# A change to a kernel

A Trainium2 kernel in raw Bass. Each change is traced through the code before it is run; then its result is given, and at the end why.

## The inputs

The reference program's inputs, by name, type and shape:

~~~text
dense_ctx: float32 [1024, 16]
ids: int32 [1024, 32]
tbl_0: float32 [12500, 16]
tbl_1: float32 [12500, 16]
tbl_2: float32 [12500, 16]
tbl_3: float32 [12500, 16]
tbl_4: float32 [125000, 16]
tbl_5: float32 [1000, 16]
tbl_6: float32 [1000, 16]
tbl_7: float32 [12500, 16]
tbl_8: float32 [125000, 16]
tbl_9: float32 [125000, 16]
tbl_10: float32 [1250, 16]
tbl_11: float32 [1000, 16]
tbl_12: float32 [1250, 16]
tbl_13: float32 [125000, 16]
tbl_14: float32 [1000, 16]
tbl_15: float32 [1000, 16]
tbl_16: float32 [1250, 16]
tbl_17: float32 [1000, 16]
tbl_18: float32 [1000, 16]
tbl_19: float32 [125000, 16]
tbl_20: float32 [1250, 16]
tbl_21: float32 [1250, 16]
tbl_22: float32 [1250, 16]
tbl_23: float32 [1250, 16]
tbl_24: float32 [1000, 16]
tbl_25: float32 [125000, 16]
tbl_26: float32 [1250, 16]
tbl_27: float32 [125000, 16]
tbl_28: float32 [1250, 16]
tbl_29: float32 [1250, 16]
tbl_30: float32 [12500, 16]
tbl_31: float32 [1000, 16]
W_top1: float32 [272, 512]
b_top1: float32 [512]
W_top2: float32 [512, 256]
b_top2: float32 [256]
W_top3: float32 [256, 1]
L0_rec_W0: float32 [128, 1024]
L0_rec_b0: float32 [128]
L0_rec_W1: float32 [128, 2048]
L0_rec_b1: float32 [128]
L0_rec_W2: float32 [128, 2048]
L0_rec_b2: float32 [128]
~~~

## The kernel

This version passes the check below.

~~~python
import concourse.bass as bass
from concourse import mybir
from contextlib import ExitStack
FIELDS = 32
EMBED = 16
BATCH = 1024
MAPS = 128
HALF = MAPS // 2
GROUPS = 4
SAMPLES = 32
CHUNKS = BATCH // SAMPLES
COLS = SAMPLES * EMBED
PER_GROUP = SAMPLES // GROUPS
TILES = FIELDS * HALF // 128
BLOCK = 4
BLOCKS = TILES // BLOCK
PAIR = 2
PAIRS = TILES // PAIR
SHIFTS = [[0, 8, 12, 16], [8, 16, 20, 24], [4, 20, 24, 28], [12, 28, 0, 4]]
MID = BLOCK
MIDQ = FIELDS
MIDN = FIELDS // 2
ROWS = 2 * FIELDS
DENSE = 16
HID1, HID2 = 512, 256
TOP_LOADS = 7
KIND = ["P", "W", "D", "P", "W", "D", "P", "W"]
ORDER = {k: [g for g in range(PAIRS) if KIND[g] == k] for k in "WPD"}
MAKE = [0, 1, 2, 3, 4, ("low", 2), 5, 6, 7, ("low", 5)]
USE = [1, 0, 4, 2, 3, 7, 5, 6]
SPLIT = [g for g in range(PAIRS) if KIND[g] != "W"]
L0_PAIRS = 2
NW, NP, ND = (len(ORDER[k]) for k in "WPD")
WRING, PRING, DRING = 4, 3, 2
W_CHUNK = 2 * NW + L0_PAIRS
assert W_CHUNK % WRING == 0 and 2 * NP % PRING == 0 and 2 * ND % DRING == 0
def shift(k, quarter):
    return SHIFTS[quarter][k // BLOCK] + k % BLOCK
def is_last(c):
    return isinstance(c, int) and c == CHUNKS - 1
def whole0(c, g):
    return g if isinstance(c, int) and c == 0 else L0_PAIRS + W_CHUNK * (c - 1) + NW + g
def number(layer, c, g):
    kind, j = KIND[g], ORDER[KIND[g]].index(g)
    if kind == "W":
        before = 0 if layer == 1 else NW + (0 if is_last(c) else L0_PAIRS)
        return L0_PAIRS + W_CHUNK * c + before + j
    n = NP if kind == "P" else ND
    return 2 * n * c + (layer - 1) * n + j
def slot0(c, g):
    return (g if isinstance(c, int) and c == 0 else L0_PAIRS + NW + g) % WRING
def slot(layer, c, g):
    kind = KIND[g]
    at_zero = number(layer, CHUNKS - 1 if is_last(c) else 0, g)
    return at_zero % {"W": WRING, "P": PRING, "D": DRING}[kind]
def wait(eng, semaphore, count):
    if not (isinstance(count, int) and count < 1):
        eng.wait_ge(semaphore, count)
def dlrm_tower(nc, tables, ids, field_base, dense_t, w0a, w0b, w0ma, w0mb,
               w1_whole, w1_split, w2_whole, w2_split,
               bias0, bias1, bias2, wt1, bt1, wt2, bt2, wt3, out):
    fp32 = mybir.dt.float32
    fp32r = mybir.dt.float32r
    i32 = mybir.dt.int32
    ALU = mybir.AluOpType
    ACT = mybir.ActivationFunctionType
    AX = mybir.AxisListType
    ctx = ExitStack()
    with ctx:
        def sb(name, shape, dt=fp32):
            return ctx.enter_context(nc.sbuf_tensor(name, shape, dt))
        def sem(name):
            return ctx.enter_context(nc.semaphore(name))
        scratch = nc.dram_tensor("x_scratch", [CHUNKS, ROWS, COLS], fp32, kind="Internal")
        ids_sb = sb("ids_sb", [128, CHUNKS * PER_GROUP], i32)
        base_sb = sb("base_sb", [128, 1])
        rows_sb = sb("rows_sb", [128, CHUNKS * PER_GROUP], i32)
        rows_now = [sb(f"rows_now{s}", [128, PER_GROUP], i32) for s in range(2)]
        gathered = [sb(f"gathered{s}", [128, PER_GROUP * EMBED]) for s in range(2)]
        xsh = [sb(f"xsh{s}", [128, TILES, COLS]) for s in range(2)]
        xall = [sb(f"xall{s}", [128, COLS]) for s in range(2)]
        whole = [sb(f"whole{s}", [128, PAIR, COLS]) for s in range(WRING)]
        pfull = sb("pfull", [128, PRING, PAIR, COLS])
        phigh = [sb(f"phigh{s}", [128, PAIR, COLS], fp32r) for s in range(PRING)]
        plow = [sb(f"plow{s}", [128, PAIR, COLS], fp32r) for s in range(PRING)]
        dhigh = [sb(f"dhigh{s}", [128, PAIR, COLS], fp32r) for s in range(DRING)]
        dlow = [sb(f"dlow{s}", [128, PAIR, COLS], fp32r) for s in range(DRING)]
        zmid = sb("zmid", [128, COLS])
        kept01 = [sb(f"kept01{s}", [128, COLS]) for s in range(2)]
        kept2 = [sb(f"kept2{s}", [128, COLS]) for s in range(2)]
        pool01 = sb("pool01", [128, BATCH])
        pool2 = sb("pool2", [128, BATCH])
        w0ma_sb = sb("w0ma_sb", [128, MAPS])
        w0mb_sb = sb("w0mb_sb", [128, MAPS])
        w0 = sb("w0", [128, BLOCK, MAPS])
        w0m = sb("w0m", [128, MAPS])
        ww = {n: sb(f"w{n}_whole", [128, PAIR * NW, MAPS]) for n in (1, 2)}
        wh = {n: sb(f"w{n}_high", [128, PAIR * len(SPLIT), MAPS], fp32r) for n in (1, 2)}
        wl = {n: sb(f"w{n}_low", [128, PAIR * len(SPLIT), MAPS], fp32r) for n in (1, 2)}
        bias = [sb(f"bias{n}_sb", [128, 1]) for n in range(3)]
        wt1_sb = sb("wt1_sb", [128, 2, HID1])
        wt1d_sb = sb("wt1d_sb", [DENSE, HID1])
        dense_sb = sb("dense_sb", [DENSE, BATCH])
        bt1_sb = sb("bt1_sb", [128, HID1 // 128])
        wt2_sb = sb("wt2_sb", [128, HID1 // 128, HID2])
        bt2_sb = sb("bt2_sb", [128, HID2 // 128])
        wt3_sb = sb("wt3_sb", [128, HID2 // 128])
        hid1 = xsh[0][:, 0:HID1 // 128 * 2, :].rearrange("p (m h) n -> p m (h n)", h=2)
        hid2 = xsh[1][:, 0:HID2 // 128 * 2, :].rearrange("p (m h) n -> p m (h n)", h=2)
        flat = pfull[:, :, :, :].rearrange("p s t n -> p (s t n)")
        n_split = PAIR * len(SPLIT) * MAPS
        wraw = {n: flat[:, (n - 1) * n_split:n * n_split].rearrange("p (t m) -> p t m", m=MAPS)
                for n in (1, 2)}
        w0a_sb = whole[2][:, 0, :].rearrange("p (t m) -> p t m", m=MAPS)
        w0b_sb = whole[2][:, 1, :].rearrange("p (t m) -> p t m", m=MAPS)
        y_sb = whole[3][0:1, :, :].rearrange("p t n -> p (t n)")
        banks = ctx.enter_context(nc.psum_tensor("banks", [128, 8, COLS], fp32))
        y0, y1, y2 = (banks[:, n, :] for n in range(3))
        h1, h2 = (banks[:, n, :] for n in range(3, 5))
        xps = banks[:, 5, :]
        dfull = banks[:, 6:8, :]
        ids_loaded = sem("ids_loaded")
        rows_ready = sem("rows_ready")
        rows_staged = sem("rows_staged")
        gather_done = [sem(f"gather_done{s}") for s in range(2)]
        scratch_written = [sem(f"scratch_written{s}") for s in range(2)]
        xall_loaded = [sem(f"xall_loaded{s}") for s in range(2)]
        xsh_loaded = [[sem(f"xsh_loaded{s}_{b}") for b in range(BLOCKS)] for s in range(2)]
        w0_loaded = sem("w0_loaded")
        w12_loaded = sem("w12_loaded")
        bias_loaded = sem("bias_loaded")
        top_loaded = sem("top_loaded")
        w0_ready = sem("w0_ready")
        weights_staged = sem("weights_staged")
        high_weights = sem("high_weights")
        low_weights = sem("low_weights")
        xps_ready = sem("xps_ready")
        made = {k: sem(f"made_{k}") for k in "WPD"}
        high = {k: sem(f"high_{k}") for k in "PD"}
        low = {k: sem(f"low_{k}") for k in "PD"}
        used = {k: sem(f"used_{k}") for k in "WPD"}
        mid_ready = sem("mid_ready")
        y0_ready = sem("y0_ready")
        h1_ready = sem("h1_ready")
        h2_ready = sem("h2_ready")
        kept0_ready = sem("kept0_ready")
        kept1_ready = sem("kept1_ready")
        kept2_ready = sem("kept2_ready")
        pooled01 = sem("pooled01")
        pooled2 = sem("pooled2")
        hid1_psum = sem("hid1_psum")
        hid1_ready = sem("hid1_ready")
        hid2_psum = sem("hid2_psum")
        hid2_ready = sem("hid2_ready")
        y_psum = sem("y_psum")
        y_ready = sem("y_ready")
        y_stored = sem("y_stored")
        def shifted_rows(first, tiles):
            return bass.AP(tensor=scratch, offset=first * COLS,
                           ap=[[ROWS * COLS, CHUNKS], [COLS, FIELDS], [COLS, tiles], [1, COLS]])
        block = ctx.enter_context(nc.Block())
        def both_copies(j):
            return bass.AP(tensor=scratch, offset=j * PER_GROUP * EMBED,
                           ap=[[ROWS * COLS, CHUNKS], [COLS, FIELDS], [FIELDS * COLS, 2],
                               [1, PER_GROUP * EMBED]])
        def out_ready(eng, layer, c):
            g = USE[-1]
            eng.wait_ge(used[KIND[g]], number(layer, c, g) + 1)
        @block.sync
        def _(sp):
            sp.dma_start(ids_sb[:, :], ids).then_inc(ids_loaded, 16)
            sp.dma_start(base_sb[:, :], field_base).then_inc(ids_loaded, 16)
            def feed(c, s, i, first=False):
                sp.wait_ge(gather_done[s], 16 * PER_GROUP * (i + 1))
                for j in range(GROUPS):
                    sp.dma_start(
                        both_copies(j)[c],
                        gathered[s][j * FIELDS:(j + 1) * FIELDS, :].unsqueeze(1)
                        .to_broadcast([FIELDS, 2, PER_GROUP * EMBED]),
                    ).then_inc(scratch_written[s], 16)
                sp.wait_ge(scratch_written[s], 16 * GROUPS * (i + 1))
                for b in range(BLOCKS):
                    if not first:
                        g = b * BLOCK // PAIR + 1
                        sp.wait_ge(made[KIND[g]], number(2, c - 2, g) + 1)
                    for q in range(GROUPS):
                        sp.dma_start(
                            xsh[s][q * FIELDS:(q + 1) * FIELDS, b * BLOCK:(b + 1) * BLOCK, :],
                            shifted_rows(SHIFTS[q][b], BLOCK)[c],
                        ).then_inc(xsh_loaded[s][b], 16)
                    if b == 0:
                        for j in range(GROUPS):
                            sp.dma_start(xall[s][j * FIELDS:(j + 1) * FIELDS, :],
                                         scratch[c, 0:FIELDS, :]).then_inc(xall_loaded[s], 16)
            for s in range(2):
                feed(s, s, 0, first=True)
            with sp.Fori(1, CHUNKS // 2) as i:
                for s in range(2):
                    feed(2 * i + s, s, i)
            sp.wait_ge(y_ready, 2)
            sp.dma_start(out.rearrange("b one -> one b"), y_sb).then_inc(y_stored, 16)
            sp.wait_ge(y_stored, 16)
        @block.gpsimd
        def _(pool):
            def stage_rows(c, s):
                nc.gpsimd.tensor_copy(rows_now[s][:, :], rows_sb[:, bass.ds(c * PER_GROUP, PER_GROUP)]
                                      ).then_inc(rows_staged, 1)
                pool.wait_ge(rows_staged, 1)
                pool.sem_inc(rows_staged, -1)
            def gather(s, n):
                pool.indirect_dma_start(
                    out=gathered[s][:, n * EMBED:(n + 1) * EMBED], out_offset=None,
                    in_=tables,
                    in_offset=bass.IndirectOffsetOnAxis(ap=rows_now[s][:, n:n + 1], axis=0),
                ).then_inc(gather_done[s], 16)
            def take_low(layer, c, g):
                n, k = number(layer, c, g), slot(layer, c, g)
                pool.wait_ge(high["P"], n + 1)
                wait(pool, used["P"], n - PRING + 1)
                nc.gpsimd.tensor_tensor(plow[k][:, :, :], pfull[:, k, :, :], phigh[k][:, :, :],
                                        ALU.subtract).then_inc(low["P"], 1)
            half = PER_GROUP // 2
            share = [half * (j + 1) // NP - half * j // NP for j in range(NP)]
            def free_buffer(s, i):
                pool.wait_ge(scratch_written[s], 16 * GROUPS * (i + 1))
            def chunk(c, s, i):
                for layer, ahead, first in ((1, 2, half), (2, 3, 0)):
                    gathers = not (isinstance(c, int) and c + ahead >= CHUNKS)
                    to = s if ahead == 2 else 1 - s
                    if gathers and first == 0:
                        free_buffer(to, i + s)
                        stage_rows(c + ahead, to)
                    n = first
                    for j, g in enumerate(ORDER["P"]):
                        take_low(layer, c, g)
                        for _ in range(share[j] if gathers else 0):
                            gather(to, n)
                            n += 1
            pool.wait_ge(rows_ready, 1)
            for s in range(2):
                stage_rows(s, s)
                for n in range(PER_GROUP):
                    gather(s, n)
            free_buffer(0, 0)
            stage_rows(2, 0)
            for n in range(half):
                gather(0, n)
            for s in range(2):
                chunk(s, s, 0)
            with pool.Fori(1, CHUNKS // 2 - 2) as i:
                for s in range(2):
                    chunk(2 * i + s, s, i)
            for c in range(CHUNKS - 4, CHUNKS):
                chunk(c, c % 2, c // 2)
        @block.scalar
        def _(act):
            act.dma_start(w0a_sb, w0a).then_inc(w0_loaded, 16)
            act.dma_start(w0b_sb, w0b).then_inc(w0_loaded, 16)
            act.dma_start(w0ma_sb[MIDQ:MIDQ + MIDN, :], w0ma).then_inc(w0_loaded, 16)
            act.dma_start(w0mb_sb[MIDQ:MIDQ + MIDN, :], w0mb).then_inc(w0_loaded, 16)
            for n, b in enumerate((bias0, bias1, bias2)):
                act.dma_start(bias[n][:, :], b).then_inc(bias_loaded, 16)
            for n, w in ((1, w1_split), (2, w2_split)):
                act.dma_start(wraw[n], w).then_inc(weights_staged, 16)
            for n, w in ((1, w1_whole), (2, w2_whole)):
                act.dma_start(ww[n][:, :, :], w).then_inc(w12_loaded, 16)
            act.wait_ge(weights_staged, 2 * 16)
            for n in (1, 2):
                nc.scalar.copy(wh[n][:, :, :], wraw[n]).then_inc(high_weights, 1)
            top = [(wt1_sb[:, :, :], wt1[0:2 * 128, :].rearrange("(t p) n -> p t n", p=128)),
                   (wt1d_sb[:, :], wt1[2 * 128:2 * 128 + DENSE, :]),
                   (dense_sb[:, :], dense_t), (bt1_sb[:, :], bt1),
                   (wt2_sb[:, :, :], wt2.rearrange("(t p) n -> p t n", p=128)),
                   (bt2_sb[:, :], bt2), (wt3_sb[:, :], wt3)]
            act.wait_ge(bias_loaded, 3 * 16)
            def relu(dst, src, b):
                return nc.scalar.activation(dst, src, ACT.Relu, bias=b)
            def copy_x(c, s, i):
                act.wait_ge(xall_loaded[s], 16 * GROUPS * (i + 1))
                wait(act, mid_ready, c)
                nc.scalar.copy(xps, xall[s][:, :]).then_inc(xps_ready, 1)
            def take_high(layer, c, g):
                kind, n, k = KIND[g], number(layer, c, g), slot(layer, c, g)
                full = pfull[:, k, :, :] if kind == "P" else dfull
                act.wait_ge(made[kind], n + 1)
                wait(act, used[kind], n - (PRING if kind == "P" else DRING) + 1)
                nc.scalar.copy((phigh if kind == "P" else dhigh)[k][:, :, :], full
                               ).then_inc(high[kind], 1)
            def after_layer0(c, s):
                act.wait_ge(y0_ready, c + 1)
                if not (isinstance(c, int) and c == 0):
                    g = PAIRS - 1
                    act.wait_ge(made[KIND[g]], number(1, c - 1, g) + 1)
                relu(h1[0:HALF, :], y0[HALF:MAPS, :], bias[0][HALF:MAPS, :])
                relu(h1[HALF:MAPS, :], y0[HALF:MAPS, :], bias[0][HALF:MAPS, :]).then_inc(h1_ready, 1)
                wait(act, pooled01, c - 1)
                relu(kept01[s][0:HALF, :], y0[0:HALF, :], bias[0][0:HALF, :]).then_inc(kept0_ready, 1)
            def after_layer2(c, s):
                out_ready(act, 2, c)
                wait(act, pooled2, c - 1)
                relu(kept2[s][:, :], y2, bias[2][:, :]).then_inc(kept2_ready, 1)
            def chunk(c, s, i, first=False, last=False):
                for g in SPLIT[:3]:
                    take_high(1, c, g)
                if not first:
                    after_layer2(c - 1, 1 - s)
                take_high(1, c, SPLIT[3])
                if not last:
                    copy_x(c + 1, 1 - s, i + s)
                take_high(1, c, SPLIT[4])
                out_ready(act, 1, c)
                relu(h2[0:HALF, :], y1[0:HALF, :], bias[1][0:HALF, :])
                relu(h2[HALF:MAPS, :], y1[0:HALF, :], bias[1][0:HALF, :]).then_inc(h2_ready, 1)
                take_high(2, c, SPLIT[0])
                relu(kept01[s][HALF:MAPS, :], y1[HALF:MAPS, :], bias[1][HALF:MAPS, :]
                     ).then_inc(kept1_ready, 1)
                for g in SPLIT[1:3]:
                    take_high(2, c, g)
                if not last:
                    after_layer0(c + 1, 1 - s)
                for g in SPLIT[3:]:
                    take_high(2, c, g)
            copy_x(0, 0, 0)
            after_layer0(0, 0)
            for s in range(2):
                chunk(s, s, 0, first=s == 0)
            for dst, src in top:
                act.dma_start(dst, src).then_inc(top_loaded, 16)
            with act.Fori(1, CHUNKS // 2 - 1) as i:
                for s in range(2):
                    chunk(2 * i + s, s, i)
            for s in range(2):
                chunk(CHUNKS - 2 + s, s, CHUNKS // 2 - 1, last=s == 1)
            after_layer2(CHUNKS - 1, 1)
            act.wait_ge(top_loaded, TOP_LOADS * 16)
            for n in range(2):
                for m in range(HID1 // 128):
                    act.wait_ge(hid1_psum, n * (HID1 // 128) + m + 1)
                    relu(hid1[:, m, n * COLS:(n + 1) * COLS], banks[:, n * 4 + m, :],
                         bt1_sb[:, m:m + 1]).then_inc(hid1_ready, 1)
            for n in range(2):
                for m in range(HID2 // 128):
                    act.wait_ge(hid2_psum, n * (HID2 // 128) + m + 1)
                    relu(hid2[:, m, n * COLS:(n + 1) * COLS], banks[:, n * 2 + m, :],
                         bt2_sb[:, m:m + 1]).then_inc(hid2_ready, 1)
            for n in range(2):
                act.wait_ge(y_psum, n + 1)
                nc.scalar.copy(y_sb[:, n * COLS:(n + 1) * COLS], banks[0:1, 4 + n, :]).then_inc(y_ready, 1)
        @block.vector
        def _(dve):
            dve.wait_ge(ids_loaded, 2 * 16)
            nc.vector.tensor_scalar(rows_sb[:, :], ids_sb[:, :], base_sb[:, 0:1], None,
                                    ALU.add).then_inc(rows_ready, 1)
            dve.wait_ge(w0_loaded, 4 * 16)
            nc.vector.tensor_copy(w0[0:FIELDS, 0, :], w0a_sb[0:FIELDS, 0, :]).then_inc(w0_ready, 1)
            for q in range(1, GROUPS):
                part = slice(q * FIELDS, (q + 1) * FIELDS)
                nc.vector.tensor_tensor(w0[part, 0, :], w0a_sb[part, 0, :], w0b_sb[part, 0, :],
                                        ALU.add).then_inc(w0_ready, 1)
            nc.vector.tensor_tensor(w0[:, 1:BLOCK, :], w0a_sb[:, 1:BLOCK, :], w0b_sb[:, 1:BLOCK, :],
                                    ALU.add).then_inc(w0_ready, 1)
            mid = slice(MIDQ, MIDQ + MIDN)
            nc.vector.tensor_tensor(w0m[mid, :], w0ma_sb[mid, :], w0mb_sb[mid, :],
                                    ALU.add).then_inc(w0_ready, 1)
            for n in (1, 2):
                dve.wait_ge(high_weights, n)
                nc.vector.tensor_tensor(wl[n][:, :, :], wraw[n], wh[n][:, :, :],
                                        ALU.subtract).then_inc(low_weights, 1)
            def twice(t):
                return t.unsqueeze(1).to_broadcast([128, PAIR, COLS])
            def make(layer, c, s, g):
                kind, n, k = KIND[g], number(layer, c, g), slot(layer, c, g)
                if kind == "W":
                    wait(dve, used["W"], n - WRING + 1)
                    dst = whole[k][:, :, :]
                elif kind == "P":
                    wait(dve, low["P"], n - PRING + 1)
                    dst = pfull[:, k, :, :]
                else:
                    wait(dve, low["D"], n)
                    dst = dfull
                nc.vector.tensor_tensor(dst, xsh[s][:, g * PAIR:(g + 1) * PAIR, :],
                                        twice(h1 if layer == 1 else h2), ALU.mult
                                        ).then_inc(made[kind], 1)
            def take_low(layer, c, g):
                n, k = number(layer, c, g), slot(layer, c, g)
                dve.wait_ge(high["D"], n + 1)
                wait(dve, used["D"], n - DRING + 1)
                nc.vector.tensor_tensor(dlow[k][:, :, :], dfull, dhigh[k][:, :, :],
                                        ALU.subtract).then_inc(low["D"], 1)
            def layer0(c, s, i):
                dve.wait_ge(xps_ready, c + 1)
                dve.wait_ge(xsh_loaded[s][0], 16 * GROUPS * (i + 1))
                for g in range(L0_PAIRS):
                    n = whole0(c, g)
                    wait(dve, used["W"], n - WRING + 1)
                    nc.vector.tensor_tensor(whole[slot0(c, g)][:, :, :],
                                            xsh[s][:, g * PAIR:(g + 1) * PAIR, :], twice(xps),
                                            ALU.mult).then_inc(made["W"], 1)
                dve.wait_ge(xsh_loaded[s][MID // BLOCK], 16 * GROUPS * (i + 1))
                wait(dve, y0_ready, c)
                nc.vector.tensor_tensor(zmid[mid, :], xsh[s][mid, MID, :], xps[mid, :],
                                        ALU.mult).then_inc(mid_ready, 1)
            def pool_kept2(c, s):
                dve.wait_ge(kept2_ready, c + 1)
                nc.vector.tensor_reduce(pool2[:, bass.ds(c * SAMPLES, SAMPLES)],
                                        kept2[s][:, :].rearrange("p (b e) -> p b e", e=EMBED),
                                        axis=AX.X, op=ALU.add).then_inc(pooled2, 1)
            def pool_kept01(c, s):
                dve.wait_ge(kept0_ready, c + 1)
                dve.wait_ge(kept1_ready, c + 1)
                nc.vector.tensor_reduce(pool01[:, bass.ds(c * SAMPLES, SAMPLES)],
                                        kept01[s][:, :].rearrange("p (b e) -> p b e", e=EMBED),
                                        axis=AX.X, op=ALU.add).then_inc(pooled01, 1)
            def chunk(c, s, i, first=False, last=False):
                for layer, h_ready in ((1, h1_ready), (2, h2_ready)):
                    dve.wait_ge(h_ready, c + 1)
                    for step in MAKE:
                        if isinstance(step, tuple):
                            take_low(layer, c, step[1])
                            if layer == 1 and step == MAKE[5] and not first:
                                pool_kept2(c - 1, 1 - s)
                            continue
                        if layer == 1 and step % (BLOCK // PAIR) == 0:
                            dve.wait_ge(xsh_loaded[s][step * PAIR // BLOCK], 16 * GROUPS * (i + 1))
                        make(layer, c, s, step)
                    if layer == 1 and not last:
                        layer0(c + 1, 1 - s, i + s)
                pool_kept01(c, s)
            layer0(0, 0, 0)
            for s in range(2):
                chunk(s, s, 0, first=s == 0)
            with dve.Fori(1, CHUNKS // 2 - 1) as i:
                for s in range(2):
                    chunk(2 * i + s, s, i)
            for s in range(2):
                chunk(CHUNKS - 2 + s, s, CHUNKS // 2 - 1, last=s == 1)
            pool_kept2(CHUNKS - 1, 1)
        @block.tensor
        def _(pe):
            def contract(layer, c, y):
                for g in USE:
                    kind, n, k = KIND[g], number(layer, c, g), slot(layer, c, g)
                    start, stop = g == USE[0], g == USE[-1]
                    if kind == "W":
                        pe.wait_ge(made["W"], n + 1)
                        j = ORDER["W"].index(g) * PAIR
                        terms = [(ww[layer][:, j + t, :], whole[k][:, t, :]) for t in range(PAIR)]
                    else:
                        pe.wait_ge(low[kind], n + 1)
                        j = SPLIT.index(g) * PAIR
                        zh, zl = (phigh, plow) if kind == "P" else (dhigh, dlow)
                        terms = []
                        for t in range(PAIR):
                            terms += [(wh[layer][:, j + t, :], zh[k][:, t, :]),
                                      (wh[layer][:, j + t, :], zl[k][:, t, :]),
                                      (wl[layer][:, j + t, :], zh[k][:, t, :])]
                    for m, (w, z) in enumerate(terms):
                        last = nc.tensor.matmul(y, w, z, start=start and m == 0,
                                                stop=stop and m == len(terms) - 1)
                    last.then_inc(used[kind], 1)
            def layer0(c):
                wait(pe, kept0_ready, c)
                for g in range(L0_PAIRS):
                    pe.wait_ge(made["W"], whole0(c, g) + 1)
                    for t in range(PAIR):
                        last = nc.tensor.matmul(y0, w0[:, g * PAIR + t, :], whole[slot0(c, g)][:, t, :],
                                                start=g == 0 and t == 0, stop=False)
                    last.then_inc(used["W"], 1)
                pe.wait_ge(mid_ready, c + 1)
                nc.tensor.matmul(y0, w0m[MIDQ:MIDQ + MIDN, :], zmid[MIDQ:MIDQ + MIDN, :],
                                 start=False, stop=True).then_inc(y0_ready, 1)
            def chunk(c, last=False):
                wait(pe, kept1_ready, c)
                contract(1, c, y1)
                if not last:
                    layer0(c + 1)
                wait(pe, kept2_ready, c)
                contract(2, c, y2)
            pe.wait_ge(w0_ready, GROUPS + 2)
            layer0(0)
            pe.wait_ge(w12_loaded, 2 * 16)
            pe.wait_ge(low_weights, 2)
            for c in range(2):
                chunk(c)
            with pe.Fori(1, CHUNKS // 2 - 1) as i:
                for s in range(2):
                    chunk(2 * i + s)
            for s in range(2):
                chunk(CHUNKS - 2 + s, last=s == 1)
            pe.wait_ge(top_loaded, TOP_LOADS * 16)
            pe.wait_ge(pooled01, CHUNKS)
            pe.wait_ge(pooled2, CHUNKS)
            for n in range(2):
                cols = slice(n * COLS, (n + 1) * COLS)
                for m in range(HID1 // 128):
                    maps = slice(m * 128, (m + 1) * 128)
                    bank = banks[:, n * 4 + m, :]
                    nc.tensor.matmul(bank, wt1_sb[:, 0, maps], pool01[:, cols], start=True, stop=False)
                    nc.tensor.matmul(bank, wt1_sb[:, 1, maps], pool2[:, cols], start=False, stop=False)
                    nc.tensor.matmul(bank, wt1d_sb[:, maps], dense_sb[:, cols],
                                     start=False, stop=True).then_inc(hid1_psum, 1)
            for n in range(2):
                cols = slice(n * COLS, (n + 1) * COLS)
                pe.wait_ge(hid1_ready, (n + 1) * (HID1 // 128))
                for m in range(HID2 // 128):
                    for k in range(HID1 // 128):
                        last = nc.tensor.matmul(banks[:, n * 2 + m, :],
                                                wt2_sb[:, k, m * 128:(m + 1) * 128], hid1[:, k, cols],
                                                start=k == 0, stop=k == HID1 // 128 - 1)
                    last.then_inc(hid2_psum, 1)
            for n in range(2):
                cols = slice(n * COLS, (n + 1) * COLS)
                pe.wait_ge(hid2_ready, (n + 1) * (HID2 // 128))
                for k in range(HID2 // 128):
                    last = nc.tensor.matmul(banks[0:1, 4 + n, :], wt3_sb[:, k:k + 1], hid2[:, k, cols],
                                            start=k == 0, stop=k == HID2 // 128 - 1)
                last.then_inc(y_psum, 1)
def kernel(**inputs):
    import numpy as np
    import concourse.bacc as bacc
    from concourse.bass_utils import run_bass_kernel_spmd
    a = {k: np.asarray(v) for k, v in inputs.items()}
    tables = [a[f"tbl_{f}"] for f in range(FIELDS)]
    first_row = np.cumsum([0] + [t.shape[0] for t in tables[:-1]])
    ids = a["ids"].reshape(CHUNKS, GROUPS, PER_GROUP, FIELDS).transpose(1, 3, 0, 2)
    p = np.arange(128)[:, None]
    shifts = np.array([[shift(k, q) for k in range(TILES)] for q in range(GROUPS)])[p[:, 0] // FIELDS]
    field = (p % FIELDS + shifts) % FIELDS
    w0 = a["L0_rec_W0"].reshape(MAPS, FIELDS, FIELDS)
    own, other = np.broadcast_to(p % FIELDS, (128, BLOCK)), field[:, :BLOCK]
    mid = np.arange(MIDN)
    w1 = a["L0_rec_W1"].reshape(MAPS, FIELDS, HALF)
    w2 = a["L0_rec_W2"].reshape(MAPS, FIELDS, HALF)
    swap = np.r_[HALF:MAPS, 0:HALF]
    w1 = w1[swap][:, field, p % HALF].transpose(1, 2, 0)
    w2 = w2[:, field, p % HALF].transpose(1, 2, 0)
    whole_tiles = [g * PAIR + t for g in ORDER["W"] for t in range(PAIR)]
    split_tiles = [g * PAIR + t for g in SPLIT for t in range(PAIR)]
    arrays = {
        "tables": np.concatenate(tables, axis=0),
        "ids": ids.reshape(128, CHUNKS * PER_GROUP),
        "field_base": np.tile(first_row, GROUPS).astype(np.float32)[:, None],
        "dense_t": a["dense_ctx"].T,
        "w0a": w0[:, own, other].transpose(1, 2, 0),
        "w0b": w0[:, other, own].transpose(1, 2, 0),
        "w0ma": w0[:, mid, mid + MIDN].T,
        "w0mb": w0[:, mid + MIDN, mid].T,
        "w1_whole": w1[:, whole_tiles],
        "w1_split": w1[:, split_tiles],
        "w2_whole": w2[:, whole_tiles],
        "w2_split": w2[:, split_tiles],
        "bias0": a["L0_rec_b0"][:, None],
        "bias1": a["L0_rec_b1"][swap][:, None],
        "bias2": a["L0_rec_b2"][:, None],
        "wt1": a["W_top1"],
        "bt1": a["b_top1"].reshape(HID1 // 128, 128).T,
        "wt2": a["W_top2"],
        "bt2": a["b_top2"].reshape(HID2 // 128, 128).T,
        "wt3": a["W_top3"].reshape(HID2 // 128, 128).T,
    }
    nc = bacc.Bacc("TRN2", target_bir_lowering=False, num_devices=1)
    arrays = {f"in_{k}": np.ascontiguousarray(v) for k, v in arrays.items()}
    args = [nc.dram_tensor(k, v.shape, mybir.dt.from_np(v.dtype), kind="ExternalInput").ap()
            for k, v in arrays.items()]
    args.append(nc.dram_tensor("out_y", (BATCH, 1), mybir.dt.float32, kind="ExternalOutput").ap())
    dlrm_tower(nc, *args)
    return run_bass_kernel_spmd(nc, [arrays], core_ids=[0]).results[0]["out_y"]
~~~

## The check

Each version is built for the chip and then run in the instruction-level simulator with its race detector on. The run must end, and the outputs must be finite and agree with the reference within bounds. A version can fail by a data race, a semaphore race, a deadlock, NaN or inf, wrong values, a read of memory that it has not written, or a refusal by the build. The simulator fills memory that was never written with NaN and refuses most reads of bytes that still belong to an earlier tile. The race detector takes semaphore waits and drains, with what follows from them, as order. Queue order serves between TensorE's matmuls and transposes, except in the row-tile case below; on another engine it does not order a compute instruction's write after an earlier compute instruction's read, whatever the distance. It also counts as data races, when nothing orders them, two engines on one PSUM bank and 32-partition quadrant, reads included; two matmuls from different row tiles of one tiling mode into one bank and quadrant; and two Pool instructions in which different Q7 cores both read or both write the same 16 partitions, the cores being counted from each operand's start partition. A wait on an engine's compute instruction covers its earlier compute instructions. Most reads of SBUF or PSUM bytes last written under another tensor's name are refused, padding included.

## Change 1, to the kernel above

~~~diff
--- before.py
+++ after.py
@@ -18,8 +18,8 @@
 PAIRS = TILES // PAIR
 SHIFTS = [[0, 8, 12, 16], [8, 16, 20, 24], [4, 20, 24, 28], [12, 28, 0, 4]]
 MID = BLOCK
-MIDQ = FIELDS
 MIDN = FIELDS // 2
+MID_HH, MID_LH, MID_HL = (slice(q * FIELDS, q * FIELDS + MIDN) for q in (1, 2, 3))
 ROWS = 2 * FIELDS
 DENSE = 16
 HID1, HID2 = 512, 256
@@ -85,7 +85,9 @@
         plow = [sb(f"plow{s}", [128, PAIR, COLS], fp32r) for s in range(PRING)]
         dhigh = [sb(f"dhigh{s}", [128, PAIR, COLS], fp32r) for s in range(DRING)]
         dlow = [sb(f"dlow{s}", [128, PAIR, COLS], fp32r) for s in range(DRING)]
-        zmid = sb("zmid", [128, COLS])
+        midfull = sb("midfull", [128, COLS])
+        midhigh = sb("midhigh", [128, COLS], fp32r)
+        zmid = sb("zmid", [128, COLS], fp32r)
         kept01 = [sb(f"kept01{s}", [128, COLS]) for s in range(2)]
         kept2 = [sb(f"kept2{s}", [128, COLS]) for s in range(2)]
         pool01 = sb("pool01", [128, BATCH])
@@ -94,6 +96,7 @@
         w0mb_sb = sb("w0mb_sb", [128, MAPS])
         w0 = sb("w0", [128, BLOCK, MAPS])
         w0m = sb("w0m", [128, MAPS])
+        wmid = sb("wmid", [128, MAPS], fp32r)
         ww = {n: sb(f"w{n}_whole", [128, PAIR * NW, MAPS]) for n in (1, 2)}
         wh = {n: sb(f"w{n}_high", [128, PAIR * len(SPLIT), MAPS], fp32r) for n in (1, 2)}
         wl = {n: sb(f"w{n}_low", [128, PAIR * len(SPLIT), MAPS], fp32r) for n in (1, 2)}
@@ -139,7 +142,10 @@
         high = {k: sem(f"high_{k}") for k in "PD"}
         low = {k: sem(f"low_{k}") for k in "PD"}
         used = {k: sem(f"used_{k}") for k in "WPD"}
-        mid_ready = sem("mid_ready")
+        zeroed = sem("zeroed")
+        mid_full = sem("mid_full")
+        mid_high = sem("mid_high")
+        mid_low = sem("mid_low")
         y0_ready = sem("y0_ready")
         h1_ready = sem("h1_ready")
         h2_ready = sem("h2_ready")
@@ -219,8 +225,13 @@
                 wait(pool, used["P"], n - PRING + 1)
                 nc.gpsimd.tensor_tensor(plow[k][:, :, :], pfull[:, k, :, :], phigh[k][:, :, :],
                                         ALU.subtract).then_inc(low["P"], 1)
+            def take_mid_low(c):
+                pool.wait_ge(mid_high, c + 1)
+                nc.gpsimd.tensor_tensor(zmid[MID_HL, :], midfull[MID_HL, :], midhigh[MID_HL, :],
+                                        ALU.subtract).then_inc(mid_low, 1)
             half = PER_GROUP // 2
-            share = [half * (j + 1) // NP - half * j // NP for j in range(NP)]
+            share = [half // NP] * NP
+            share[0] += half % NP
             def free_buffer(s, i):
                 pool.wait_ge(scratch_written[s], 16 * GROUPS * (i + 1))
             def chunk(c, s, i):
@@ -233,6 +244,8 @@
                     n = first
                     for j, g in enumerate(ORDER["P"]):
                         take_low(layer, c, g)
+                        if layer == 1 and j == NP - 1 and not is_last(c):
+                            take_mid_low(c + 1)
                         for _ in range(share[j] if gathers else 0):
                             gather(to, n)
                             n += 1
@@ -245,6 +258,7 @@
             stage_rows(2, 0)
             for n in range(half):
                 gather(0, n)
+            take_mid_low(0)
             for s in range(2):
                 chunk(s, s, 0)
             with pool.Fori(1, CHUNKS // 2 - 2) as i:
@@ -256,14 +270,18 @@
         def _(act):
             act.dma_start(w0a_sb, w0a).then_inc(w0_loaded, 16)
             act.dma_start(w0b_sb, w0b).then_inc(w0_loaded, 16)
-            act.dma_start(w0ma_sb[MIDQ:MIDQ + MIDN, :], w0ma).then_inc(w0_loaded, 16)
-            act.dma_start(w0mb_sb[MIDQ:MIDQ + MIDN, :], w0mb).then_inc(w0_loaded, 16)
+            act.dma_start(w0ma_sb[MID_HH, :], w0ma).then_inc(w0_loaded, 16)
+            act.dma_start(w0mb_sb[MID_HH, :], w0mb).then_inc(w0_loaded, 16)
             for n, b in enumerate((bias0, bias1, bias2)):
                 act.dma_start(bias[n][:, :], b).then_inc(bias_loaded, 16)
             for n, w in ((1, w1_split), (2, w2_split)):
                 act.dma_start(wraw[n], w).then_inc(weights_staged, 16)
             for n, w in ((1, w1_whole), (2, w2_whole)):
                 act.dma_start(ww[n][:, :, :], w).then_inc(w12_loaded, 16)
+            act.wait_ge(w0_ready, GROUPS + 2)
+            act.wait_ge(zeroed, 2)
+            nc.scalar.copy(wmid[MID_HH, :], w0m[MID_HH, :])
+            nc.scalar.copy(wmid[MID_HL, :], w0m[MID_HH, :]).then_inc(high_weights, 1)
             act.wait_ge(weights_staged, 2 * 16)
             for n in (1, 2):
                 nc.scalar.copy(wh[n][:, :, :], wraw[n]).then_inc(high_weights, 1)
@@ -277,7 +295,8 @@
                 return nc.scalar.activation(dst, src, ACT.Relu, bias=b)
             def copy_x(c, s, i):
                 act.wait_ge(xall_loaded[s], 16 * GROUPS * (i + 1))
-                wait(act, mid_ready, c)
+                if not (isinstance(c, int) and c == 0):
+                    act.wait_ge(made["W"], whole0(c - 1, L0_PAIRS - 1) + 1)
                 nc.scalar.copy(xps, xall[s][:, :]).then_inc(xps_ready, 1)
             def take_high(layer, c, g):
                 kind, n, k = KIND[g], number(layer, c, g), slot(layer, c, g)
@@ -286,6 +305,12 @@
                 wait(act, used[kind], n - (PRING if kind == "P" else DRING) + 1)
                 nc.scalar.copy((phigh if kind == "P" else dhigh)[k][:, :, :], full
                                ).then_inc(high[kind], 1)
+            def take_mid_high(c):
+                act.wait_ge(mid_full, c + 1)
+                wait(act, y0_ready, c)
+                for dst in (midhigh[MID_HL, :], zmid[MID_LH, :]):
+                    nc.scalar.copy(dst, midfull[MID_HL, :])
+                nc.scalar.copy(zmid[MID_HH, :], midfull[MID_HL, :]).then_inc(mid_high, 1)
             def after_layer0(c, s):
                 act.wait_ge(y0_ready, c + 1)
                 if not (isinstance(c, int) and c == 0):
@@ -308,6 +333,8 @@
                 if not last:
                     copy_x(c + 1, 1 - s, i + s)
                 take_high(1, c, SPLIT[4])
+                if not last:
+                    take_mid_high(c + 1)
                 out_ready(act, 1, c)
                 relu(h2[0:HALF, :], y1[0:HALF, :], bias[1][0:HALF, :])
                 relu(h2[HALF:MAPS, :], y1[0:HALF, :], bias[1][0:HALF, :]).then_inc(h2_ready, 1)
@@ -321,6 +348,7 @@
                 for g in SPLIT[3:]:
                     take_high(2, c, g)
             copy_x(0, 0, 0)
+            take_mid_high(0)
             after_layer0(0, 0)
             for s in range(2):
                 chunk(s, s, 0, first=s == 0)
@@ -359,11 +387,15 @@
                                         ALU.add).then_inc(w0_ready, 1)
             nc.vector.tensor_tensor(w0[:, 1:BLOCK, :], w0a_sb[:, 1:BLOCK, :], w0b_sb[:, 1:BLOCK, :],
                                     ALU.add).then_inc(w0_ready, 1)
-            mid = slice(MIDQ, MIDQ + MIDN)
-            nc.vector.tensor_tensor(w0m[mid, :], w0ma_sb[mid, :], w0mb_sb[mid, :],
+            nc.vector.tensor_tensor(w0m[MID_HH, :], w0ma_sb[MID_HH, :], w0mb_sb[MID_HH, :],
                                     ALU.add).then_inc(w0_ready, 1)
+            nc.vector.memset(zmid[:, :], 0.0).then_inc(zeroed, 1)
+            nc.vector.memset(wmid[:, :], 0.0).then_inc(zeroed, 1)
+            dve.wait_ge(high_weights, 1)
+            nc.vector.tensor_tensor(wmid[MID_LH, :], w0m[MID_HH, :], wmid[MID_HH, :],
+                                    ALU.subtract).then_inc(low_weights, 1)
             for n in (1, 2):
-                dve.wait_ge(high_weights, n)
+                dve.wait_ge(high_weights, 1 + n)
                 nc.vector.tensor_tensor(wl[n][:, :, :], wraw[n], wh[n][:, :, :],
                                         ALU.subtract).then_inc(low_weights, 1)
             def twice(t):
@@ -390,6 +422,10 @@
                                         ALU.subtract).then_inc(low["D"], 1)
             def layer0(c, s, i):
                 dve.wait_ge(xps_ready, c + 1)
+                dve.wait_ge(xsh_loaded[s][MID // BLOCK], 16 * GROUPS * (i + 1))
+                wait(dve, mid_low, c)
+                nc.vector.tensor_tensor(midfull[MID_HL, :], xsh[s][MID_HH, MID, :], xps[MID_HH, :],
+                                        ALU.mult).then_inc(mid_full, 1)
                 dve.wait_ge(xsh_loaded[s][0], 16 * GROUPS * (i + 1))
                 for g in range(L0_PAIRS):
                     n = whole0(c, g)
@@ -397,10 +433,6 @@
                     nc.vector.tensor_tensor(whole[slot0(c, g)][:, :, :],
                                             xsh[s][:, g * PAIR:(g + 1) * PAIR, :], twice(xps),
                                             ALU.mult).then_inc(made["W"], 1)
-                dve.wait_ge(xsh_loaded[s][MID // BLOCK], 16 * GROUPS * (i + 1))
-                wait(dve, y0_ready, c)
-                nc.vector.tensor_tensor(zmid[mid, :], xsh[s][mid, MID, :], xps[mid, :],
-                                        ALU.mult).then_inc(mid_ready, 1)
             def pool_kept2(c, s):
                 dve.wait_ge(kept2_ready, c + 1)
                 nc.vector.tensor_reduce(pool2[:, bass.ds(c * SAMPLES, SAMPLES)],
@@ -467,9 +499,9 @@
                         last = nc.tensor.matmul(y0, w0[:, g * PAIR + t, :], whole[slot0(c, g)][:, t, :],
                                                 start=g == 0 and t == 0, stop=False)
                     last.then_inc(used["W"], 1)
-                pe.wait_ge(mid_ready, c + 1)
-                nc.tensor.matmul(y0, w0m[MIDQ:MIDQ + MIDN, :], zmid[MIDQ:MIDQ + MIDN, :],
-                                 start=False, stop=True).then_inc(y0_ready, 1)
+                pe.wait_ge(mid_low, c + 1)
+                nc.tensor.matmul(y0, wmid[:, :], zmid[:, :], start=False, stop=True
+                                 ).then_inc(y0_ready, 1)
             def chunk(c, last=False):
                 wait(pe, kept1_ready, c)
                 contract(1, c, y1)
@@ -478,9 +510,10 @@
                 wait(pe, kept2_ready, c)
                 contract(2, c, y2)
             pe.wait_ge(w0_ready, GROUPS + 2)
+            pe.wait_ge(low_weights, 1)
             layer0(0)
             pe.wait_ge(w12_loaded, 2 * 16)
-            pe.wait_ge(low_weights, 2)
+            pe.wait_ge(low_weights, 3)
             for c in range(2):
                 chunk(c)
             with pe.Fori(1, CHUNKS // 2 - 1) as i:
~~~

### Trace

1. Hunks in order.
- Constants: `MIDQ` goes; `MID_HH`, `MID_LH`, `MID_HL` are partitions 32-47, 64-79, 96-111.
- Buffers: `midfull`, `midhigh` (fp32r) and `wmid` (fp32r) are added; `zmid` becomes fp32r.
- Semaphores: `mid_ready` goes; `zeroed`, `mid_full`, `mid_high`, `mid_low` come.
- Pool: `take_mid_low` on partitions 96-111; `share` is rewritten; calls before chunk 0 and after layer 1's last `take_low`.
- ACT: `w0ma`/`w0mb` slices, two `wmid` copies, the `copy_x` wait, and `take_mid_high`.
- DVE: two memsets, the `wmid[MID_LH]` subtract, `1 + n`, and the mid product moved to the front of `layer0`.
- PE: one 128-row fp32r matmul on `wmid`, `zmid`; `low_weights` waits of 1 and 3.

2. Space, per partition. ids, base, rows, rows_now and gathered take 3140 bytes. `xsh` takes 65536, `xall` 4096, `whole` 16384, and pfull/phigh/plow 36864. dhigh/dlow take 16384, zmid 2048, kept and pool buffers 16384, and w0ma/w0mb/w0/w0m 3584. ww/wh/wl take 26624, bias 12, wt1 4096, wt1d 2048, dense 4096, wt2 4096, and bt1/bt2/wt3 32. The sum is 205424. The change adds 2048+2048+512 = 4608, giving 210032. The Trainium skill's SBUF page leaves about 208 KiB (212992) after the descriptor scratch, so about 2.9 KB remain.

3. Weight setup. `w0_ready` gets 1+3+1+1 = 6 increments, and ACT waits for `GROUPS + 2` = 6 and `zeroed` 2. It then writes wmid 32-47 and 96-111; the second copy increments `high_weights` to 1. DVE waits for 1 and writes `wmid[MID_LH]`. Its inputs `w0m[MID_HH]` and `wmid[MID_HH]` both start at 32, so they share a quadrant. DVE's own write of `w0m` is ordered through ACT's wait. `high_weights` then reaches 2 and 3 for n = 1, 2, matching `1 + n`. `low_weights` ends at 3, and PE waits for 1 and then 3. These counts agree.

4. Are all 128 rows of the new matmul written? The memsets cover both tensors, and ACT waits `zeroed` 2 before its first write. Rows 32-47 hold wH·zH, 64-79 wL·zH, 96-111 wH·zL; the rest are zero. No NaN enters the array, and the product is the three-term split already used for the P and D tiles.

5. `wraw` aliases `pfull`; is the DVE read still ordered before the first P make? PE's `made["W"]` wait in `layer0(0)` covers the earlier DVE subtracts. `y0_ready`, then `h1_ready`, carries this back to DVE before `make`. The removed `mid_ready` is not needed there.

6. `copy_x` now waits `made["W"]` at `whole0(c - 1, 1) + 1`. For c=1 this is 2; for c=2 it is 6+1 = 7 (made: 2 + 3 + 2); for c=31 it is 238+1 = 239. That DVE instruction follows the mid product, so every read of `xps` is covered before bank 5 is overwritten.

7. WAR on the mid buffers. `midfull` for c: DVE waits `mid_low` ≥ c, and Pool's increment followed `mid_high`, so the ACT reads are covered too. `midhigh`: ACT waits `mid_full` ≥ c+1, which comes after that same DVE wait. `zmid`: ACT waits `y0_ready` ≥ c; Pool inherits this through `mid_high`. `xsh` block 1: SP's wait on `made["P"]` for g=3 of layer 2 comes after the mid read. No byte conflict across engines is found.

8. Can the new waits form a cycle? In chunk 0, ACT does take_high g=0,2,3, then 5, `copy_x(1)`, take_high 6, `take_mid_high(1)`. The last needs `mid_full` ≥ 2, issued by DVE after all its layer 1 makes and after `xps_ready` 2, and `y0_ready` ≥ 1. Pool does take_low 0, 3, 6, then waits `mid_high` ≥ 2. PE's contract(1,0) needs no mid value. Chunk c+1's gathers finish during chunk c-1. The start works: `take_mid_low(0)` needs only `mid_full` 1. In the last chunk both `not is_last(c)` and `not last` skip the pair. There is no cycle.

9. `share`: half=4, NP=3 gives `[2,1,1]`, sum 4, against `[1,1,2]` before. Columns 4-7 and 0-3 are still all gathered.

10. Pool's neighbours. `take_low` runs on operands starting at partition 0, so core 6 reads and writes partitions 96-111. `take_mid_low` has all operands starting at 96 with 16 partitions. Counted from the operand's start partition, that is core 0 on partitions 96-111. Different cores therefore read and write the same 16 partitions. The check counts this as a race even between reads, so disjoint bytes do not appear to excuse it. The Trainium skill's GPSIMD page says consecutive Pool instructions are no barrier between Q7 cores, so a semaphore path is needed.

11. Is there such a path from `take_low(1, 0, 6)` to `take_mid_low(1)`? The former raises `low["P"]` to 3. The latter waits `mid_high` ≥ 2. Behind that are ACT's waits `mid_full` ≥ 2 and `y0_ready` ≥ 1, and its earlier `take_high`, where g=6 has n=2 and waits for used P ≥ 0 only. Behind `mid_full` are DVE's makes; `wait(dve, low["P"], n - PRING + 1)` for n=2 asks 0. Nothing waits for `low["P"]` ≥ 3, since PE's contract wait on it comes before `y0_ready` 2, not 1. In a middle chunk c=10 the g=6 number is 62, and DVE asks low ≥ 60 while 63 would be needed. The pair is unordered in every chunk but the last.

12. The other neighbour: `take_mid_low(1)` then `take_low(2, 0, 0)`. That waits `high["P"]` ≥ 4, which follows `h2_ready` 1 after contract(1,0). PE's `mid_low` ≥ 2 wait sits later, in `layer0(1)`, so this pair is unordered too. `take_mid_low(0)` before `take_low(1, 0, 0)` is ordered, through `y0_ready` and `h1_ready`.

13. Weighing. Values, counts, space and cross-engine order hold. The remaining fault is Pool against Pool on partitions 96-111, core 6 against core 0, first met at `take_low(1, 0, 6)` and `take_mid_low(1)`. It depends on the program's wait graph, not on a lucky schedule. The residual doubt is whether the detector needs shared bytes; "both read" speaks against that. The forecast is a data race report.

Verdict before the run: it fails with a data race (chance of passing: 22 in 100).

### Result

The version was refused by the build.

~~~text
AssertionError: memset: ap has dtype dt.float32r, which MEMSET cannot write (the compiler back end fails NEFF generation with NCC_IXCG864, an ISA check); memset a float32 bitcast of the access pattern instead, ap.bitcast(dt.float32), which fills it with the constant's float32 bits (a float32r matmul truncates the low 12 mantissa bits of whatever the tile holds)
  line 600, in kernel: dlrm_tower(nc, *args)
  line 377, in dlrm_tower: @block.vector
  line 392, in _: nc.vector.memset(zmid[:, :], 0.0).then_inc(zeroed, 1)
~~~

## Trying a fix

The message refuses `nc.vector.memset(zmid[:, :], 0.0)` at line 392: MEMSET cannot write an access pattern of dtype float32r. Lines 600 and 377 in the message are only the calls that lead there. The change turned `zmid` from the default `fp32` into `fp32r` and added this memset; step 4 counted the rows it fills but not its dtype. The next line, `nc.vector.memset(wmid[:, :], 0.0)`, has the same slip on the new fp32r tensor `wmid` and was not reached. The repair can zero both tensors through a float32 view and leave them fp32r for the copies, subtracts and matmul. A bitcast at the two memsets does that, and zero has the same bits in either dtype. Retyping the tensors would undo the split.

~~~diff
--- before.py
+++ after.py
@@ -390,6 +390,6 @@
             nc.vector.tensor_tensor(w0m[MID_HH, :], w0ma_sb[MID_HH, :], w0mb_sb[MID_HH, :],
                                     ALU.add).then_inc(w0_ready, 1)
-            nc.vector.memset(zmid[:, :], 0.0).then_inc(zeroed, 1)
-            nc.vector.memset(wmid[:, :], 0.0).then_inc(zeroed, 1)
+            nc.vector.memset(zmid[:, :].bitcast(fp32), 0.0).then_inc(zeroed, 1)
+            nc.vector.memset(wmid[:, :].bitcast(fp32), 0.0).then_inc(zeroed, 1)
             dve.wait_ge(high_weights, 1)
             nc.vector.tensor_tensor(wmid[MID_LH, :], w0m[MID_HH, :], wmid[MID_HH, :],
~~~

Both memsets now write float32 patterns over the same bytes, so the refusal should go, with no new buffer or semaphore count. The larger risk was hidden by it: steps 10 to 12 find `take_mid_low` on Pool core 0 unordered against `take_low` on core 6, both on partitions 96-111. This patch adds no wait between them, so a data race report is the likelier outcome. Chance of passing: 14 in 100.

The patched version failed with a data race.

~~~text
RaceCondition: Serialization hazard (Pool instruction with Q7 core 6 reading SBUF partitions 96-111 then Pool instruction with Q7 core 0 reading SBUF partitions 96-111): the earlier instruction completes at semaphore $103 >= 192 and engine Pool has only waited for $103 >= 128 when the current instruction issues; two Q7 cores both reading, or both writing, the same 16 SBUF partitions at the same time can corrupt data and hang the Pool engine (seen on trn2 hardware). Make the Pool engine wait for the earlier instruction's completion before it issues the current one.
Earlier instruction:
[cut]
~~~

### A second try, on top of the first

The memset refusal is gone; the Pool fault it hid now shows. The message names core 6, then core 0, both reading partitions 96-111; the instruction texts are cut. Counts 192 and 128 on $103 fit `gather_done[0]`: eight gathers make 128, `free_buffer(0, 0)` covers them, and four more reach 192. So the pair is likely `gather(0, n)`, reading `rows_now` from partition 0, and `take_mid_low(0)`, whose operands start at 96. Steps 10 to 12 found the same clash with `take_low`. The change set it off by giving `MID_HL` quarter 3. Either waits or explicit drains must separate it from every gather, `take_low` and `tensor_copy`, or its cores must match theirs. Quarter 0 is unused; starting at 0, core 0 serves partitions 0-15 in all of them, which cures every neighbour at once.

~~~diff
--- before.py
+++ after.py
@@ -20,5 +20,5 @@
 MID = BLOCK
 MIDN = FIELDS // 2
-MID_HH, MID_LH, MID_HL = (slice(q * FIELDS, q * FIELDS + MIDN) for q in (1, 2, 3))
+MID_HH, MID_LH, MID_HL = (slice(q * FIELDS, q * FIELDS + MIDN) for q in (1, 2, 0))
 ROWS = 2 * FIELDS
 DENSE = 16
~~~

Every Pool operand now starts at partition 0, so no two cores share a block of 16 partitions. `wmid` and `zmid` move their third term together to rows 0-15, the other rows stay zero, and the sum is unchanged. DVE inputs still both start at 32. No wait, count or byte of space changes. The remaining risk is a later fault, since the run stopped near the start of the Pool program. Chance of passing: 86 in 100.

The patched version passed the check.

The run confirms both patches together; the patched version was not run on a chip. The second patch cures the fault: the same Q7 core now serves each block of partitions in every Pool instruction. It adds no wait and gives up no part of the change. The second try guessed at the left-out lines when it named `gather(0, n)` and `take_mid_low(0)`. Waits before and after `take_mid_low` were another place.

## Why change 1 failed

The rule that the build applies is that MEMSET cannot write float32r. Before the change no `memset` stood in the kernel, and its float32r tiles were written only by copies and subtracts. The second rule is the check's: two Pool instructions in which different Q7 cores read, or write, the same 16 partitions need a wait or an explicit drain between them. Before the change all Pool operands started at partition 0, so their cores agreed.

On a chip. The build refuses this version, so no program exists and nothing reaches a chip.

The trace in hindsight. Step 4 went wrong: "The memsets cover both tensors". It checked that every row was written but assumed that MEMSET may write float32r, though the declarations of `zmid` and `wmid` gave the dtype. Step 3 also passed over the dtype that the memsets write; it checked counts, order and quadrants. Step 13 therefore took the Pool hazard for the one remaining fault, which the refusal by the build shows to be false.

Steps 10 and 11 had the right hazard, and the pair of step 11 is unordered. They left out the gathers, which read `rows_now` from partition 0. The four gathers issued just before `take_mid_low(0)` are not covered by its wait for `mid_high`: behind that wait stands only SP's wait for the first eight gathers of `gather_done[0]`. So "first met at `take_low(1, 0, 6)`" in step 13 is false by the code.

Step 12 is false for `take_mid_low(1)` and `take_low(2, 0, 0)`. Between them `chunk` calls `stage_rows`, whose `pool.wait_ge(rows_staged, 1)` waits on a later Pool instruction and so covers the subtract. The unordered neighbours there are the gather that follows the subtract and the `tensor_copy` in `stage_rows`. Only in chunks 29 and 30, where `gathers` is false for layer 2 and the subtract still runs, does `take_low` of layer 2 follow with no such wait.

The space sum, 210032 bytes, recounts correctly, as do the `made["W"]` values 2, 7 and 239.

To carry over. When a tile's dtype becomes float32r, or a new float32r tile needs zero fill, check each instruction that writes it against that dtype; a `memset` cannot write it as float32r, and a float32 bitcast, as the message puts it, serves instead. When a Pool instruction starts at another partition than its neighbours, compare the Q7 cores with those of every neighbour, gathers included. Where they differ on a block of 16 partitions that both read or both write, match the start partitions or see that a wait or an explicit drain orders the two.
